# A change to a kernel

A Trainium2 kernel in raw Bass for eight cores. Each change is traced through the code before it is run; then its result is given, and at the end why.

## The inputs

From the reference program:

~~~python
kernel_name = 'mk_cond_seq_d2_seqx_r2_253ef5'
~~~

The reference program's inputs, by name, type and shape, before any split over the cores:

~~~text
x: float32 [4, 1024, 512]
itok_B_34_63: int32 [4]
fside_Bx16xSxS_0: float32 [4, 16, 1024, 1024]
condB_theta: float32 [4]
condB_phi: float32 [4]
mask_Bx1xSxS_bk0: bool [4, 1, 1024, 1024]
L0_cond_W_ada: float32 [512, 1024]
L0_cond_b_ada: float32 [1024]
L0_cond_Wq: float32 [512, 512]
L0_cond_bq: float32 [512]
L0_cond_Wk: float32 [512, 512]
L0_cond_bk: float32 [512]
L0_cond_Wv: float32 [512, 512]
L0_cond_bv: float32 [512]
L0_cond_Wo: float32 [512, 512]
L0_cond_bo: float32 [512]
L0_cond_W1: float32 [512, 2048]
L0_cond_b1: float32 [2048]
L0_cond_W2: float32 [2048, 512]
L0_cond_b2: float32 [512]
L0_cond_g2: float32 [512]
L0_cond_beta2: float32 [512]
~~~

## The kernel

This version passes the check below. Parts that the changes do not touch are left out, as marked.

~~~python
import math
import numpy as np
import concourse.bass as bass
from concourse import mybir
from concourse.alu_op_type import AluOpType as ALU
ACT = mybir.ActivationFunctionType
F32 = mybir.dt.float32
F32R = mybir.dt.float32r
BF16 = mybir.dt.bfloat16
U8 = mybir.dt.uint8
I32 = mybir.dt.int32
CORES = 8
P = 128
B, S, D, H, F = 4, 1024, 512, 16, 2048
SHARE = CORES // B
OWN = S // SHARE
CH = 512
NC = S // CH
DH = D // H
KT = D // P
FT = F // P
GH = P // DH
NG = H // GH
NT = OWN // P
NK = S // P
UNITS = NG * NT
STEPS = UNITS * GH
HALVES = 2 * UNITS
HALF = D // 2
TERMS = 3
RING = 13
PROJ = 1 + NC
# ... lines 33 to 39 left out
GELU = 1.702
LAG = 2
NU = 4
# ... lines 43 to 49 stand in the diff
def wait_if(eng, sem, value):
    if value > 0:
        eng.wait_ge(sem, value)
class Memory:
# ... lines 54 to 59 left out
    def put(self, place, name, shape, dt=F32):
        return self.nc.alloc_sbuf_tensor_at(name, shape, dt, offset=self.base + place)
# ... lines 62 to 64 left out
def build_program(nc, io):
    mem = Memory(nc)
    new, put = mem.new, mem.put
    ident = new("ident", [P, P])
# ... lines 69 to 92 left out
    at_q, at_k = mem.room(8 * KB), [mem.room(8 * KB) for _ in range(2)]
    at_v, at_ring = mem.room(16 * KB), mem.room(RING * 4 * KB)
    at_probT, at_mask, at_c = mem.room(32 * KB), mem.room(8 * KB), mem.room(16 * KB)
# ... lines 96 to 99 left out
    wqk = [put(at_wqk + p * 4 * KB, f"wqk{p}", [P, 2, KT, P], F32R) for p in range(2)]
    wqk_raw = put(at_wraw, "wqk_raw", [P, 2, KT, P])
# ... lines 102 to 107 left out
    xin = [put(at_probT + (16 + 8 * c) * KB, f"xin{c}", [P, NK // 2, D]) for c in range(NC)]
    xfull = [put(at_stage + r * 2 * KB, f"xfull{r}", [P, CH]) for r in range(2)]
    wv_raw = put(at_k[1], "wv_raw", [P, KT, D])
    mask8 = put(at_q + 4 * KB, "mask8", [P, NT, S], U8)
    wv = [put(at_c + p * 8 * KB, f"wv{p}", [P, KT, D], F32R) for p in range(2)]
    bv = put(at_bv, "bv", [P, D])
    wo_raw = put(at_x[1] + 8 * KB, "wo_raw", [P, KT, D])
    wo = [put(a, f"wo{p}", [P, KT, D], F32R) for p, a in enumerate((at_k[0], at_wqk))]
    bo, b2 = (put(at_wraw + i * 2 * KB, n, [P, D]) for i, n in enumerate(("bo", "b2")))
    x2 = put(at_mask, "x2", [P, NT, D])
    hn = put(at_stage, "hn", [P, D])
    hfull = put(at_stage + 2 * KB, "hfull", [P, KT, P])
# ... lines 120 to 129 stand in the diff
    ps_x, ps_ctx = (nc.alloc_psum_tensor(n, [P, CH], F32) for n in ("ps_x", "ps_ctx"))
    ps_o = [ps_x, ps_x, ps_pT[0], ps_x]
    ps_u = [ps_pT[1], ps_ctx, ps_pT[0], ps_x]
    sem = nc.alloc_semaphore
    cond_loaded, bv_loaded, wv_loaded, mask_loaded = (sem(n) for n in ("cond_loaded", "bv_loaded", "wv_loaded", "mask_loaded"))
    ada_loaded = [sem(f"ada_loaded{kt}") for kt in range(KT)]
    x_loaded = [sem(f"x_loaded{i}") for i in range(NK // 2)]
    wqk_loaded, wo_loaded, rows_loaded = (sem(n) for n in ("wqk_loaded", "wo_loaded", "rows_loaded"))
    bias_loaded = [sem(f"bias_loaded{r}") for r in range(RING)]
    w_loaded = [sem(f"w_loaded{r}") for r in range(WRING)]
    out_stored = sem("out_stored")
    ident_step, cond_step, ang_ready, sin_done, cexp_done, silu_done = (sem(n) for n in (
        "ident_step", "cond_step", "ang_ready", "sin_done", "cexp_done", "silu_done"))
    eps_set, mom_done, std_done, nmr_done, ln_step, xn_own, xn_other = (sem(n) for n in (
        "eps_set", "mom_done", "std_done", "nmr_done", "ln_step", "xn_own", "xn_other"))
# ... lines 145 to 151 stand in the diff
    pT_ready = sem("pT_ready")
    pT_out = [sem(f"pT_out{h}") for h in range(2)]
    rinv_done, rb_turned, rbT_out, pv_done, cn_done, c_hi, c_lo, poison_done = (sem(n) for n in (
        "rinv_done", "rb_turned", "rbT_out", "pv_done", "cn_done", "c_hi", "c_lo", "poison_done"))
    wo_hi, wo_lo, o_mm, x2_done, ln2_step, mom2_done, std2_done, hn_done = (sem(n) for n in (
        "wo_hi", "wo_lo", "o_mm", "x2_done", "ln2_step", "mom2_done", "std2_done", "hn_done"))
    hT_ready, h_aff, h_late, h_hi, h_lo = (sem(n) for n in ("hT_ready", "h_aff", "h_late", "h_hi", "h_lo"))
    w_hi, w_lo, u_mm, sig_done, u_done, u_hi, u_lo = (sem(n) for n in ("w_hi", "w_lo", "u_mm", "sig_done", "u_done", "u_hi", "u_lo"))
    b1s_done, nsin_done, x2b_done, y_mm, y_done, cos_done, rot_done, out_done = (sem(n) for n in (
        "b1s_done", "nsin_done", "x2b_done", "y_mm", "y_done", "cos_done", "rot_done", "out_done"))
# ... lines 162 to 168 stand in the diff
    for a, first in ((2, 7), (3, 15)):
# ... lines 170 to 184 stand in the diff
    def bias_of(n):
        a, i = divmod(n, PROJ)
        return bqs[:, a:a + 1] if i == 0 else bk[:, a:a + 1]
    def proj_bank(n):
        return early_bank[("proj", n)][:] if n < PROJ else ps_x[:]
    def turned_unit(g):
        w = g // 2 - 1
        return w if 0 <= w < UNITS else None
# ... lines 193 to 198 left out
    C_LAG = 6
    AHEAD = WRING - LAG + 1
    ROTATE_AT = range(4, 4 + 2 * NT, 2)
    EARLY_T = 2
    block = nc.Block()
    with block:
        @block.sync
        def _(sp):
            def load_x(i):
                c, r = divmod(i, NK // 4)
                sp.dma_start(xin[c][:, 2 * r:2 * r + 2, :], io["x"][:, 2 * i:2 * i + 2, :]).then_inc(x_loaded[i], 16)
            def load_wqk(a):
                if a:
                    sp.wait_ge(wq_lo, a)
                    sp.wait_ge(wk_lo, a)
                sp.dma_start(wqk_raw[:], io["wqk"][a]).then_inc(wqk_loaded, 16)
            def load_bias(s):
                un, j = divmod(s, GH)
                a, t = divmod(un, NT)
                if s >= RING:
                    sp.wait_ge(pT_ready, 2 * (s - RING + 1))
                sp.dma_start(row[s % RING][:], io["bias"][a * GH + j, t * P:(t + 1) * P, :]).then_inc(bias_loaded[s % RING], 16)
            def load_w(f):
                r = f % WRING
                if f >= WRING:
                    sp.wait_ge(w_lo, f - WRING + 1)
# ... lines 225 to 231 stand in the diff
            load_x(0)
            load_x(1)
            for kt in range(KT):
                sp.dma_start(ada[:, kt], io["W_ada"][kt * P:(kt + 1) * P, :]).then_inc(ada_loaded[kt], 16)
# ... lines 236 to 238 left out
            sp.dma_start(wv_raw[:], io["Wv"]).then_inc(wv_loaded, 16)
            sp.dma_start(mask8[:], io["mask"]).then_inc(mask_loaded, 16)
            sp.dma_start(bv[:], io["bv"].partition_broadcast(P)).then_inc(bv_loaded, 16)
# ... lines 242 to 244 left out
            for s in range(GH, RING):
                load_bias(s)
            for g in range(HALVES):
                w = turned_unit(g)
                if w is not None:
                    for s in range(GH * w + 2 * (g % 2), GH * w + 2 * (g % 2) + 2):
                        if s + RING < STEPS:
# ... lines 252 to 263 stand in the diff
                load_w(f)
            for t in range(NT):
                sp.wait_ge(out_done, t + 1)
                sp.dma_start(io["out"][t * P:(t + 1) * P, :], out_sb[:, t, :]).then_inc(out_stored, 16)
            sp.wait_ge(out_stored, 16 * NT)
        @block.gpsimd
        def _(pool):
            pool.memset(ident[:], 0.0).then_inc(ident_step, 1)
            pool.wait_ge(ident_step, 1)
            pool.affine_select(out=ident[:], in_=ident[:], compare_op=ALU.not_equal, fill=1.0, base=0,
                               pattern=[[-1, P]], channel_multiplier=1).then_inc(ident_step, 1)
            pool.wait_ge(ident_step, 2)
            pool.tensor_copy(identr[:], ident[:]).then_inc(ident_step, 1)
# ... lines 277 to 282 stand in the diff
                cols = slice(t * P, (t + 1) * P)
                pool.tensor_tensor(ctx[1][:, a, cols], cn[:, w % NCN, :], ctx[0][:, a, cols].bitcast(F32), ALU.subtract).then_inc(c_lo, 1)
            def low_w(f):
                r = f % WRING
                pool.wait_ge(w_hi, f + 1)
                pool.tensor_tensor(w_part[r][1][:], w_raw[r][:], w_part[r][0][:].bitcast(F32), ALU.subtract).then_inc(w_lo, 1)
            for kt in range(KT):
                pool.wait_ge(wv_hi, kt + 1)
                pool.tensor_tensor(wv[1][:, kt], wv_raw[:, kt], wv[0][:, kt].bitcast(F32), ALU.subtract).then_inc(wv_lo, 1)
            for s in range(STEPS):
                un, j = divmod(s, GH)
                if j == 0 and un < NT:
                    pool.wait_ge(mask_done, un + 1)
                pool.wait_ge(bias_loaded[s % RING], 16 * (s // RING + 1))
                pool.tensor_tensor(row[s % RING][:], row[s % RING][:], maskneg[:, un % NT, :], ALU.add).then_inc(mask_added, 1)
# ... lines 298 to 314 stand in the diff
                pool.tensor_tensor(x2[:, t, :], x2[:, t, :], b2[:], ALU.add).then_inc(x2b_done, 1)
        @block.tensor
        def _(pe):
            def project(n, lo, hi):
                a, i = divmod(n, PROJ)
                c = max(i - 1, 0)
                if lo == 0:
                    pe.wait_ge(wk_lo if i else wq_lo, a + 1)
                todo = [(kt, x, y) for kt in range(KT) for x, y in SPLIT]
                for m in range(lo, hi):
# ... lines 325 to 327 left out
                    mm = pe.matmul(proj_bank(n), wqk[x][:, min(i, 1), kt, :], xT[c][y][:, kt, :], start=(m == 0), stop=(m == len(todo) - 1))
                if hi == len(todo):
                    mm.then_inc(proj_mm, 1)
            def values_of(i):
                c, r = divmod(i, NK // 2)
                for kt in range(KT):
                    if i == 0:
                        pe.wait_ge(wv_lo, kt + 1)
                    for x, y in SPLIT:
# ... lines 337 to 350 stand in the diff
                a, t = divmod(un, NT)
                if g % (2 * NT) == 0:
                    pe.wait_ge(proj_lo, PROJ * (a + 1))
# ... lines 354 to 363 left out
            def turn(s):
                pe.wait_ge(exp_done, s + 1)
                for half in range(2):
                    wait_if(pe, pT_out[half], s)
                    for m in range(NK // 2):
                        kt = half * (NK // 2) + m
                        tr = pe.transpose(ps_pT[half][:, m * P:(m + 1) * P], row[s % RING][:, kt * P:(kt + 1) * P], ident[:])
                    tr.then_inc(pT_ready, 1)
            def turn_rb(w):
                pe.wait_ge(rinv_done, w + 1)
                if w == 0:
                    pe.wait_ge(v_done, NK)
                wait_if(pe, cn_done, w)
                for j in range(GH):
                    tr = pe.matmul(ps_ctx[j * DH:(j + 1) * DH, P:2 * P], rinv[:, w % 2, j:j + 1].to_broadcast([P, DH]), ident[:], start=True, stop=True)
                    tr.then_inc(rb_turned, 1)
            def context(w, tiles):
                a = w // NT
                if 0 in tiles:
                    pe.wait_ge(pT_out[0], GH * (w + 1))
                    pe.wait_ge(v_done, NK)
# ... lines 385 to 392 left out
                if NK - 1 in tiles:
                    mm.then_inc(pv_done, 1)
            def output(t):
                if t == 0:
                    pe.wait_ge(proj_lo, PROJ * NG)
                elif t == 2:
                    for half in range(2):
                        pe.wait_ge(pT_out[half], STEPS)
                else:
                    pe.wait_ge(x2_done, t - (t > 2))
                for kt in range(KT):
# ... lines 404 to 410 stand in the diff
                        mm = pe.matmul(ps_o[t][:], ctx[x][:, kt, t * P:(t + 1) * P], wo[y][:, kt, :], start=False,
                                       stop=(kt == KT - 1 and x == 1), skip_group_check=True)
                mm.then_inc(o_mm, 1)
            def turn_h(t):
                pe.wait_ge(hn_done, t + 1)
                pe.wait_ge(max_done, STEPS)
                for kt in range(KT):
                    tr = pe.transpose(ps_s[t][:, kt * P:(kt + 1) * P], hn[:, kt * P:(kt + 1) * P], ident[:])
                tr.then_inc(hT_ready, 1)
            def keep_warm(n):
                for _ in range(n):
                    pe.transpose(ps_pT[0][:, 0:P], ident[:], ident[:])
            pe.wait_ge(ident_step, 3)
            keep_warm(WARM_X)
# ... lines 425 to 441 stand in the diff
            project(1, 0, PROJ_MM)
            pe.wait_ge(proj_lo, 1)
# ... lines 444 to 456 stand in the diff
                if g < HALVES:
                    scores(g)
                for i in V_AT.get(g, ()):
# ... lines 460 to 466 stand in the diff
                if w1 is not None:
                    turn(GH * w1 + 2 * half)
                if w2 is not None:
                    context(w2, range(half * NK // 2, (half + 1) * NK // 2))
                if w1 is not None:
                    turn(GH * w1 + 2 * half + 1)
                if g in PROJ_AT:
                    n, lo, hi = PROJ_AT[g]
                    if lo == 0:
                        if n == PROJ:
                            pe.wait_ge(v_done, NK)
                        pe.wait_ge(proj_lo, n)
# ... lines 479 to 484 stand in the diff
                    pe.wait_ge(w_lo, f + 1)
                    wait_if(pe, u_done, f - len(ps_u) + 1)
                if lo == 0 and f < len(ps_u):
                    pe.wait_ge(*((pT_out[1], STEPS), (cn_done, UNITS), (x2_done, NT - 1), (x2_done, NT))[f])
                pe.wait_ge(h_lo, hi)
                for kt in range(KT):
                    for x, y in SPLIT:
                        mm = pe.matmul(ps_u[f % len(ps_u)][:, cols], w_part[r][x][:, 0, kt * P:(kt + 1) * P], hT[y][:, kt, cols],
                                       start=(kt == 0 and x + y == 0), stop=(kt == KT - 1 and x == 1))
                if hi == NT:
                    mm.then_inc(u_mm, 1)
            def second(f, t):
                if t == 0:
                    pe.wait_ge(u_lo, f + 1)
                for x, y in SPLIT:
# ... lines 500 to 527 stand in the diff
            eng.wait_ge(pT_ready, 2 * s + half + 1)
            wait_if(eng, pv_done, un - 1)
            do(probT[un % 2][:, j, half * (NK // 2):(half + 1) * (NK // 2), :],
               ps_pT[half][:].rearrange("p (m q) -> p m q", q=P)).then_inc(pT_out[half], 1)
        @block.vector
        def _(dve):
# ... lines 534 to 575 left out
            def normalise_x(i):
# ... lines 577 to 579 left out
                if c:
                    for k in range(2):
                        m = 2 * i + k
                        dve.scalar_tensor_tensor(out=nmr[:, m:m + 1], in0=mom[:, m, 0:1], scalar=-1.0, in1=rstd[:, m:m + 1],
                                                 op0=ALU.mult, op1=ALU.mult).then_inc(nmr_done, 1)
                    return
                for k in range(2):
                    m = 2 * i + k
                    dve.tensor_scalar(xin[c][:, 2 * r + k, :], xin[c][:, 2 * r + k, :], mom[:, m, 0:1], rstd[:, m:m + 1],
                                      ALU.subtract, ALU.mult).then_inc(xn_own, 1)
            def parts_own(kt):
                dve.wait_ge(xfull_done, kt + 1)
                dve.tensor_copy(xT[0][0][:, kt, :], xfull[kt % 2][:]).then_inc(x_hi, 1)
                dve.wait_ge(x_hi, kt + 1)
                dve.tensor_tensor(xT[0][1][:, kt, :], xfull[kt % 2][:], xT[0][0][:, kt, :].bitcast(F32), ALU.subtract).then_inc(x_lo, 1)
            def low_other(kt):
                dve.wait_ge(x_hi, KT + kt + 1)
# ... lines 597 to 605 stand in the diff
            def low_w(f):
                r = f % WRING
                dve.wait_ge(w_hi, f + 1)
                dve.tensor_tensor(w_part[r][1][:], w_raw[r][:], w_part[r][0][:].bitcast(F32), ALU.subtract).then_inc(w_lo, 1)
            def low_proj(n):
                dve.wait_ge(proj_hi, n + 1)
                dve.scalar_tensor_tensor(out=part_of(n, 1), in0=proj_bank(n), scalar=bias_of(n), in1=part_of(n, 0).bitcast(F32),
                                         op0=ALU.add, op1=ALU.subtract).then_inc(proj_lo, 1)
            def add_bv(i):
                dve.wait_ge(v_mm, i + 1)
                if i == 0:
                    dve.wait_ge(bv_loaded, 16)
                dve.tensor_tensor(vst[:, i, :], early_bank[("v", i)][:], bv[:], ALU.add).then_inc(v_done, 1)
# ... lines 619 to 624 left out
            dve.tensor_tensor(turn_[:], trig[:], turn_[:], ALU.mult).then_inc(silu_done, 1)
# ... lines 626 to 632 left out
            dve.tensor_scalar(bqs[:], bq, SC, None, ALU.mult).then_inc(bqs_done, 1)
# ... lines 634 to 652 left out
            add_bv(0)
            low_other(0)
            add_bv(1)
            for kt in range(1, KT):
                low_other(kt)
# ... lines 658 to 665 stand in the diff
                keys = slice(half * CH, (half + 1) * CH)
                dve.wait_ge(qk_done, g + 1)
                if half == 0:
                    dve.wait_ge(mask_added, s + 1)
                    dve.tensor_tensor_reduce(row[s % RING][:, keys], ps_s[j][:], row[s % RING][:, keys], -1.0, 3.0e38, ALU.add,
# ... lines 671 to 679 left out
            def finish_context(w):
                dve.wait_ge(pv_done, w + 1)
                dve.wait_ge(rbT_out, w + 1)
                wait_if(dve, c_lo, w - NCN + 1)
                dve.tensor_tensor(cn[:, w % NCN, :], ps_ctx[:, 0:P], rbT[:], ALU.mult).then_inc(cn_done, 1)
            def out_of(s, half):
                if not on_act(s, half):
                    copy_out(dve, dve.tensor_copy, s, half)
# ... lines 688 to 692 left out
            def residual(t):
                dve.wait_ge(o_mm, t + 1)
                dve.wait_ge(rows_loaded, 16 * 2)
                dve.wait_ge(mask_added, STEPS)
                if t == 0:
                    first_head = negmax[:, 0:GH * NT].rearrange("p (t j) -> p t j", j=GH)[:, :, 0]
                    dve.tensor_scalar(poison[:], first_head, -MASKED, 0.0, ALU.mult, ALU.mult).then_inc(poison_done, 1)
                    dve.wait_ge(poison_done, 1)
                dve.scalar_tensor_tensor(out=x2[:, t, :], in0=ps_o[t][:], scalar=poison[:, t:t + 1], in1=bo[:], op0=ALU.add, op1=ALU.add
                                         ).then_inc(x2_done, 1)
                dve.wait_ge(x2_done, t + 1)
                ln2_link(dve.bn_stats(stats2[:, t, :], x2[:, t, :]))
                dve.bn_aggr(mom2[:, t, :], stats2[:, t, :]).then_inc(mom2_done, 1)
            def normalise_h(t):
                dve.wait_ge(std2_done, t + 1)
                ln2_link(dve.reciprocal(rstd2[:, t:t + 1], rstd2[:, t:t + 1]))
                wait_if(dve, hT_ready, t)
                dve.tensor_scalar(hn[:], x2[:, t, :], mom2[:, t, 0:1], rstd2[:, t:t + 1], ALU.subtract, ALU.mult).then_inc(hn_done, 1)
            def low_h(t):
# ... lines 712 to 720 stand in the diff
                    dve.tensor_scalar(hfull[:, kt, :], ps_s[t][:, kt * P:(kt + 1) * P], g2[:, kt:kt + 1], beta2[:, kt:kt + 1],
                                      ALU.mult, ALU.add).then_inc(h_late, 1)
# ... lines 723 to 730 stand in the diff
                softmax_in(g, 1)
                if w1 is not None:
                    out_of(GH * w1 + 2 * half, 1)
                    if half == 1:
                        inverse(w1)
# ... lines 736 to 770 stand in the diff
            def add_sine(t, yv, ov, m, e):
                sn = (trig[:, 0, 2 + m:3 + m], nsin[:, m:m + 1])[e]
                return dve.scalar_tensor_tensor(out=ov[:, :, m, e], in0=yv[:, :, m, 1 - e], scalar=sn,
                                                in1=ov[:, :, m, e], op0=ALU.mult, op1=ALU.add)
# ... lines 775 to 782 left out
            for f in range(FT):
# ... lines 784 to 787 left out
                dve.scalar_tensor_tensor(out=uf[f % 2][:], in0=ps_u[f % len(ps_u)][:], scalar=b1[:, f:f + 1], in1=sig[f % 2][:],
                                         op0=ALU.add, op1=ALU.mult).then_inc(u_done, 1)
                dve.wait_ge(u_hi, f + 1)
                dve.tensor_tensor(u[f % NU][1][:], uf[f % 2][:], u[f % NU][0][:].bitcast(F32), ALU.subtract).then_inc(u_lo, 1)
                if WRING <= f + AHEAD < FT:
# ... lines 793 to 799 stand in the diff
                    dve.scalar_tensor_tensor(out=ov[:, :, m, :], in0=yv[:, :, m, :], scalar=trig[:, 1, 2 + m:3 + m],
                                             in1=ov[:, :, m, :], op0=ALU.mult, op1=ALU.add).then_inc(y_done, 1)
# ... lines 802 to 806 left out
            for t in range(NT):
                finish(t)
        @block.scalar
        def _(act):
            def root_x(i):
                act.wait_ge(mom_done, i + 1)
                act.activation(rstd[:, 2 * i:2 * i + 2], mom[:, 2 * i:2 * i + 2, 1], ACT.Sqrt, bias=eps[:, 0:1]).then_inc(std_done, 1)
# ... lines 814 to 820 stand in the diff
                act.copy(wqk[0][:, 1], wqk_raw[:, 1]).then_inc(wk_hi, 1)
            def high_proj(n):
                act.wait_ge(proj_mm, n + 1)
                if n == 0:
                    act.wait_ge(bqs_done, 1)
                if n == PROJ + 1:
                    act.wait_ge(wv_lo, KT)
                act.activation(part_of(n, 0), proj_bank(n), ACT.Identity, bias=bias_of(n)).then_inc(proj_hi, 1)
            def turn_mask(t):
                if t == 0:
                    act.wait_ge(mask_loaded, 16)
                act.activation(maskneg[:, t, :], mask8[:, t, :], ACT.Copy, scale=MASKED).then_inc(mask_done, 1)
            def normal_x(m):
                act.wait_ge(nmr_done, m - NK // 2 + 1)
                act.activation(xin[1][:, m - NK // 2, :], xin[1][:, m - NK // 2, :], ACT.Identity,
                               scale=rstd[:, m:m + 1], bias=nmr[:, m:m + 1]).then_inc(xn_other, 1)
            def full_own(kt):
                act.wait_ge(xT_ready, kt + 1)
                wait_if(act, x_lo, kt - 1)
                act.activation(xfull[kt % 2][:], ps_s[kt][:], ACT.Identity, scale=scale1[:, kt:kt + 1], bias=shift[:, kt:kt + 1]
                               ).then_inc(xfull_done, 1)
            def parts_other(kt):
                act.wait_ge(xT_ready, KT + kt + 1)
                act.activation(ps_s[kt][:], ps_s[kt][:], ACT.Identity, scale=scale1[:, kt:kt + 1], bias=shift[:, kt:kt + 1]
                               ).then_inc(xfull_done, 1)
                act.wait_ge(xfull_done, KT + kt + 1)
# ... lines 847 to 884 left out
            def out_of(s):
                for half in range(2):
                    if on_act(s, half):
                        copy_out(act, act.copy, s, half)
            def rb_out(w):
                act.wait_ge(rb_turned, GH * (w + 1))
                wait_if(act, cn_done, w)
                act.copy(rbT[:], ps_ctx[:, P:2 * P]).then_inc(rbT_out, 1)
            def high_context(w):
                a, t = divmod(w, NT)
                act.wait_ge(cn_done, w + 1)
                if w == 0:
# ... lines 897 to 915 stand in the diff
                act.activation(rstd2[:, t:t + 1], mom2[:, t, 1:2], ACT.Sqrt, bias=eps[:, 0:1]).then_inc(std2_done, 1)
            def affine_h(t):
                act.wait_ge(hT_ready, t + 1)
                wait_if(act, h_lo, t)
                for kt in range(KT):
                    aff = act.activation(hfull[:, kt, :], ps_s[t][:, kt * P:(kt + 1) * P], ACT.Identity,
# ... lines 922 to 928 stand in the diff
                act.copy(hT[0][:, :, t * P:(t + 1) * P], hfull[:]).then_inc(h_hi, 1)
            for g in range(HALVES):
                half = g % 2
                w0, w1 = g // 2, turned_unit(g)
                if half == 0 and w1 is not None:
                    exponential(GH * w1 + 2)
                    if weighted_unit(g) is not None:
                        rb_out(weighted_unit(g))
# ... lines 937 to 941 left out
                if half == 1:
                    if w1 is not None:
                        out_of(GH * w1 + 2)
                    exponential(GH * w0)
                    exponential(GH * w0 + 1)
                    if w1 is not None:
                        out_of(GH * w1 + 3)
                if g in PROJ_AT and PROJ_AT[g][2] == PROJ_MM:
                    high_proj(PROJ_AT[g][0])
                if g in WQ_AT:
# ... lines 952 to 985 stand in the diff
            def cosines(t):
                act.wait_ge(x2b_done, t + 1)
                act.wait_ge(pv_done, UNITS)
                for m in range(2):
                    mul = act.activation(out_sb[:, t, :].rearrange("p (g m e) -> p g m e", m=2, e=2)[:, :, m, :],
                                         x2[:, t, :].rearrange("p (g m e) -> p g m e", m=2, e=2)[:, :, m, :], ACT.Copy,
                                         scale=trig[:, 1, 2 + m:3 + m])
                mul.then_inc(cos_done, 1)
            for f in range(FT):
# ... lines 995 to 998 left out
                act.activation(sig[f % 2][:], ps_u[f % len(ps_u)][:], ACT.Sigmoid, scale=GELU, bias=b1s[:, f:f + 1]).then_inc(sig_done, 1)
                act.wait_ge(u_done, f + 1)
                wait_if(act, y_mm, NT * (f - NU + 1))
                act.copy(u[f % NU][0][:], uf[f % 2][:]).then_inc(u_hi, 1)
                if WRING <= f + AHEAD < FT:
                    split_w(f + AHEAD)
def kernel(**inputs):
# ... lines 1006 to 1034 left out
    io = {n: nc.dram_tensor(f"in_{n}", a.shape, mybir.dt.from_np(a.dtype), kind="ExternalInput").ap() for n, a in arrays[0].items()}
    io["out"] = nc.dram_tensor("out", [OWN, D], F32, kind="ExternalOutput").ap()
# ... lines 1037 to 1043 left out
~~~

## The check

Each version is built for the chip and then run in the instruction-level simulator with its race detector on. The run must end, and the outputs must be finite and agree with the reference within bounds. A version can fail by a data race, a semaphore race, a deadlock, NaN or inf, wrong values, a read of memory that it has not written, or a refusal by the build. The simulator fills memory that was never written with NaN and refuses most reads of bytes that still belong to an earlier tile.

## Change 1, to the kernel above

~~~diff
--- before.py
+++ after.py
@@ -43,7 +43,7 @@
 WRING = 4
 NCN = 4
 ADA_W = DH
-WARM_X, WARM_PROJ = 43, 10
+WARM_X, WARM_ADA, WARM_PROJ = 58, 6, 14
 KB = 1024
 PARAMS = (("freq", HALF // P), ("turns", 2), ("b_ada", 2 * KT), ("bq", NG), ("bk", NG), ("b1", FT), ("g2", KT), ("beta2", KT))
 SPLIT = ((0, 0), (0, 1), (1, 0))
@@ -120,10 +120,11 @@
     hT = [put(at_probT + p * 8 * KB, f"hT{p}", [P, KT, OWN], F32R) for p in range(2)]
     w_raw = [put(at_x[1] + r * 4 * KB, f"w_raw{r}", [P, 2, D]) for r in range(WRING)]
     w_part = [[put(a + p * 4 * KB, f"w_part{r}_{p}", [P, 2, D], F32R) for p in range(2)]
-              for r, a in enumerate((at_k[1], at_q, at_probT + 16 * KB, at_probT + 24 * KB))]
-    u = [[put(at_ring + (2 * r + p) * 2 * KB, f"u{r}_{p}", [P, OWN], F32R) for p in range(2)] for r in range(NU)]
-    sig = [put(at_ring + (2 * NU + r) * 2 * KB, f"sig{r}", [P, OWN]) for r in range(2)]
-    uf = [put(at_ring + (2 * NU + 2 + r) * 2 * KB, f"uf{r}", [P, OWN]) for r in range(2)]
+              for r, a in enumerate((at_ring, at_ring + 8 * KB, at_k[1], at_q))]
+    at_u = at_ring + 16 * KB
+    u = [[put(at_u + (2 * r + p) * 2 * KB, f"u{r}_{p}", [P, OWN], F32R) for p in range(2)] for r in range(NU)]
+    sig = [put(at_u + (2 * NU + r) * 2 * KB, f"sig{r}", [P, OWN]) for r in range(2)]
+    uf = [put(at_u + (2 * NU + 2 + r) * 2 * KB, f"uf{r}", [P, OWN]) for r in range(2)]
     out_sb = put(at_v, "out_sb", [P, NT, D])
     ps_s = [nc.alloc_psum_tensor(f"ps_s{j}", [P, CH], F32) for j in range(GH)]
     ps_pT = [nc.alloc_psum_tensor(f"ps_pT{r}", [P, CH], F32) for r in range(2)]
@@ -145,7 +146,7 @@
     ada_mm, ada_copied, ada_turned, ada_done, bqs_done = (sem(n) for n in ("ada_mm", "ada_copied", "ada_turned", "ada_done", "bqs_done"))
     xT_ready, xfull_done, x_hi, x_lo = (sem(n) for n in ("xT_ready", "xfull_done", "x_hi", "x_lo"))
     wv_hi, wv_lo, v_mm, v_done = (sem(n) for n in ("wv_hi", "wv_lo", "v_mm", "v_done"))
-    wq_hi, wk_hi, wq_lo, wk_lo = (sem(n) for n in ("wq_hi", "wk_hi", "wq_lo", "wk_lo"))
+    wq_scaled, wq_hi, wk_hi, wq_lo, wk_lo = (sem(n) for n in ("wq_scaled", "wq_hi", "wk_hi", "wq_lo", "wk_lo"))
     proj_mm, proj_hi, proj_lo = (sem(n) for n in ("proj_mm", "proj_hi", "proj_lo"))
     mask_done, mask_added, qk_done, half_done, max_done, exp_done = (sem(n) for n in (
         "mask_done", "mask_added", "qk_done", "half_done", "max_done", "exp_done"))
@@ -162,7 +163,7 @@
     SC = 1.0 / math.sqrt(DH)
     EARLY = [("proj", 0), ("proj", 1), ("v", 0), ("v", 1), ("v", 2), ("v", 3), ("proj", 2)]
     TURN_AT = 4
-    V_AT = {0: (4, 5), 1: (6, 7)}
+    V_AT = {0: (5,), 1: (6, 7)}
     early_bank = {("proj", 0): ps_x, ("proj", 1): ps_ctx, ("v", 0): ps_x, ("v", 1): ps_ctx, ("v", 2): ps_x,
                   ("v", 3): ps_ctx, ("proj", 2): ps_x, ("v", 4): ps_ctx, ("v", 5): ps_x, ("v", 6): ps_ctx, ("v", 7): ps_x}
     PROJ_AT = {2: (3, 0, 12), 3: (4, 0, 6), 4: (4, 6, 12), 5: (5, 0, 6), 6: (5, 6, 12)}
@@ -170,15 +171,13 @@
         for i, (start, n) in enumerate(((first, 2), (first + 2, 3), (first + 5, 3))):
             for k in range(n):
                 PROJ_AT[start + k] = (PROJ * a + i, k * PROJ_MM // n, (k + 1) * PROJ_MM // n)
-    WQ_AT, WK_AT = {4: 2, 12: 3}, {6: 2, 15: 3}
-    WO_AT, WO_PIECES = 25, 5
+    WQ_AT, WK_AT = {4: 2, 12: 3}, {7: 2, 15: 3}
+    POOL_WQK_AT = {1: (12, 12), 2: (22, 26), 3: (38, 43)}
+    WO_AT, WO_LOAD_AT = 26, 23
     FIRST_O = UNITS - NT
     OUTPUT_AT = {2 * FIRST_O + 6: 0, 2 * FIRST_O + 8: 1}
     def on_act(s, half):
         return half == 0 or s % GH == 1
-    def wo_piece(x, i):
-        lo, hi = (i * KT * D // WO_PIECES // 2 * 2, (i + 1) * KT * D // WO_PIECES // 2 * 2)
-        return x[:].rearrange("p k n -> p (k n)")[:, lo:hi]
     def part_of(n, p):
         a, i = divmod(n, PROJ)
         return qp[a % 2][p][:] if i == 0 else kp[a % 2][p][:, (i - 1) * CH:i * CH]
@@ -225,7 +224,7 @@
                 elif r < 2:
                     sp.wait_ge(proj_mm, NG * PROJ)
                 else:
-                    sp.wait_ge(wo_lo, WO_PIECES)
+                    sp.wait_ge(wo_lo, KT)
                 sp.dma_start(w_raw[r][:], io["W12"][f]).then_inc(w_loaded[r], 16)
             sp.dma_start(tok_i[:], io["tok"]).then_inc(cond_loaded, 16)
             sp.dma_start(small["params"][:], io["params"]).then_inc(cond_loaded, 16)
@@ -252,12 +251,17 @@
                             load_bias(s + RING)
                 if g in (2, 8):
                     load_wqk(2 if g == 2 else 3)
-                if g == 23:
-                    sp.wait_ge(proj_mm, NG * PROJ)
-                    sp.dma_start(wo_raw[:], io["Wo"]).then_inc(wo_loaded, 16)
+                if WO_LOAD_AT <= g < WO_LOAD_AT + KT:
+                    i = g - WO_LOAD_AT
+                    if i == 0:
+                        sp.wait_ge(proj_mm, NG * PROJ)
+                    sp.dma_start(wo_raw[:, i], io["Wo"][:, i]).then_inc(wo_loaded, 16)
+                if g == WO_LOAD_AT + KT:
                     sp.wait_ge(wk_lo, NG)
+                    sp.wait_ge(wq_lo, NG)
                     for dst, n in ((bo, "bo"), (b2, "b2")):
                         sp.dma_start(dst[:], io[n].partition_broadcast(P)).then_inc(rows_loaded, 16)
+                if g == WO_LOAD_AT + KT + 1:
                     load_w(0)
                     load_w(1)
             for f in range(2, FT):
@@ -277,6 +281,12 @@
             def low_wk(a):
                 pool.wait_ge(wk_hi, a + 1)
                 pool.tensor_tensor(wqk[1][:, 1], wqk_raw[:, 1], wqk[0][:, 1].bitcast(F32), ALU.subtract).then_inc(wk_lo, 1)
+            def low_wq(a):
+                pool.wait_ge(wq_hi, a + 1)
+                pool.tensor_tensor(wqk[1][:, 0], wqk_raw[:, 0], wqk[0][:, 0].bitcast(F32), ALU.subtract).then_inc(wq_lo, 1)
+            def low_wo(kt):
+                pool.wait_ge(wo_hi, kt + 1)
+                pool.tensor_tensor(wo[1][:, kt], wo_raw[:, kt], wo[0][:, kt].bitcast(F32), ALU.subtract).then_inc(wo_lo, 1)
             def low_context(w):
                 pool.wait_ge(c_hi, w + 1)
                 a, t = divmod(w, NT)
@@ -298,17 +308,25 @@
                 if s == GH - 1:
                     pool.tensor_scalar(b1s[:], b1, GELU, None, ALU.mult).then_inc(b1s_done, 1)
                     pool.tensor_scalar(nsin[:], trig[:, 0, 2:4], -1.0, None, ALU.mult).then_inc(nsin_done, 1)
-                for g, a in WK_AT.items():
-                    if s == 2 * g + 12:
+                for a, (first, second) in POOL_WQK_AT.items():
+                    if s == first:
+                        low_wq(a)
+                    if s == second:
                         low_wk(a)
                 if j == 1 and un >= C_LAG:
                     low_context(un - C_LAG)
-            for w in range(UNITS - C_LAG, UNITS - 1):
+            for w in range(UNITS - C_LAG, FIRST_O):
                 low_context(w)
+            for kt in range(KT):
+                low_wo(kt)
+            low_context(UNITS - 4)
+            low_context(UNITS - 3)
             low_w(0)
+            low_context(UNITS - 2)
+            low_w(1)
             low_context(UNITS - 1)
-            for f in range(1, WRING):
-                low_w(f)
+            low_w(2)
+            low_w(3)
             for t in range(NT):
                 pool.wait_ge(hn_done, t + 1)
                 pool.wait_ge(rows_loaded, 16 * 2)
@@ -337,14 +355,20 @@
                         mm = pe.matmul(early_bank[("v", i)][:], xT[c][x][:, kt, r * P:(r + 1) * P], wv[y][:, kt, :],
                                        start=(kt == 0 and x + y == 0), stop=(kt == KT - 1 and x == 1))
                 mm.then_inc(v_mm, 1)
-            def turn_x(c, lo, hi):
-                for kt in range(lo, hi):
-                    if c:
-                        pe.wait_ge(xfull_done, kt + 1)
+            def turn_own(first):
+                for r in range(first, first + 2):
+                    pe.wait_ge(xn_own, r + 1)
+                    for kt in range(KT):
+                        tr = pe.transpose(ps_s[kt][:, r * P:(r + 1) * P], xin[0][:, r, kt * P:(kt + 1) * P], ident[:])
+                        if r == NK // 2 - 1:
+                            tr.then_inc(xT_ready, 1)
+            def turn_other():
+                for kt in range(KT):
+                    pe.wait_ge(xfull_done, kt + 1)
                     for r in range(NK // 2):
                         if kt == 0:
-                            pe.wait_ge(xn_other if c else xn_own, r + 1)
-                        tr = pe.transpose(ps_s[kt][:, r * P:(r + 1) * P], xin[c][:, r, kt * P:(kt + 1) * P], ident[:])
+                            pe.wait_ge(xn_other, r + 1)
+                        tr = pe.transpose(ps_s[kt][:, r * P:(r + 1) * P], xin[1][:, r, kt * P:(kt + 1) * P], ident[:])
                     tr.then_inc(xT_ready, 1)
             def scores(g):
                 un, half = divmod(g, 2)
@@ -404,7 +428,7 @@
                     for part in range(2):
                         pe.matmul(ps_o[t][:, kt * P:(kt + 1) * P], xT[0][part][:, kt, t * P:(t + 1) * P], identr[:],
                                   start=(kt == 0 and part == 0), stop=False, skip_group_check=True)
-                pe.wait_ge(wo_lo, WO_PIECES)
+                pe.wait_ge(wo_lo, KT)
                 pe.wait_ge(c_lo, FIRST_O + t + 1)
                 for kt in range(KT):
                     for x, y in SPLIT:
@@ -425,17 +449,19 @@
             pe.wait_ge(silu_done, 4)
             quarter = 2 * D // NG
             for kt in range(KT):
+                if kt == 1 or kt == 2:
+                    keep_warm(WARM_ADA)
+                if kt == 2 or kt == 3:
+                    turn_own(2 * (kt - 2))
                 pe.wait_ge(ada_loaded[kt], 16)
                 for m in range(NG):
                     mm = pe.matmul(ps_x[m * ADA_W:(m + 1) * ADA_W, 0:quarter], silu[:, kt, :],
                                    ada[:, kt, m * quarter:(m + 1) * quarter], start=(kt == 0), stop=(kt == KT - 1))
             mm.then_inc(ada_mm, 1)
-            turn_x(0, 0, KT // 2)
             pe.wait_ge(ada_copied, 1)
             for m in range(2):
                 tr = pe.transpose(ps_ctx[:, m * P:(m + 1) * P], ada_row[:, m * P:(m + 1) * P], ident[:])
             tr.then_inc(ada_turned, 1)
-            turn_x(0, KT // 2, KT)
             keep_warm(WARM_PROJ)
             pe.wait_ge(ada_done, 1)
             project(0, 0, PROJ_MM)
@@ -444,13 +470,15 @@
             values_of(0)
             pe.wait_ge(proj_lo, 2)
             values_of(1)
-            turn_x(1, 0, KT)
+            turn_other()
             pe.wait_ge(v_done, 1)
             values_of(2)
             pe.wait_ge(v_done, 2)
             values_of(3)
             pe.wait_ge(v_done, 3)
             project(2, 0, PROJ_MM)
+            pe.wait_ge(v_done, 4)
+            values_of(4)
             for g in range(HALVES + 2):
                 w1, w2 = turned_unit(g), weighted_unit(g)
                 half = g % 2
@@ -460,7 +488,7 @@
                     if i == 5:
                         pe.wait_ge(proj_lo, PROJ)
                     else:
-                        pe.wait_ge(v_done, {4: 4, 6: 5, 7: 6}[i])
+                        pe.wait_ge(v_done, i - 1)
                     values_of(i)
                 if w2 is not None and half == 0:
                     turn_rb(w2)
@@ -479,6 +507,8 @@
                     project(n, lo, hi)
                 if g in OUTPUT_AT:
                     output(OUTPUT_AT[g])
+                if g == HALVES:
+                    turn_h(0)
             def hidden(f, lo, hi):
                 r, cols = f % WRING, slice(lo * P, hi * P)
                 if lo == 0:
@@ -500,28 +530,31 @@
                     mm = pe.matmul(ps_s[t][:], u[f % NU][x][:, t * P:(t + 1) * P], w_part[f % WRING][y][:, 1, :],
                                    start=(f == 0 and x + y == 0), stop=(f == FT - 1 and x == 1))
                 mm.then_inc(y_mm, 1)
-            turn_h(0)
+            turn_h(1)
             turn_rb(UNITS - 1)
             output(2)
             context(UNITS - 1, range(NK))
-            turn_h(1)
             hidden(0, 0, EARLY_T)
-            output(3)
             hidden(1, 0, EARLY_T)
             turn_h(2)
+            output(3)
             hidden(2, 0, EARLY_T)
             hidden(3, 0, EARLY_T)
             turn_h(3)
-            for f in range(FT + LAG):
-                if f < len(ps_u):
-                    hidden(f, EARLY_T, NT)
-                elif f < FT:
-                    hidden(f, 0, NT)
-                if LAG <= f < FT + LAG - 2:
+            for f in range(len(ps_u)):
+                hidden(f, EARLY_T, NT)
+                if f >= LAG:
                     for t in range(NT):
                         second(f - LAG, t)
+            for f in range(len(ps_u), FT - 1):
+                hidden(f, 0, NT)
+                for t in range(NT if f < FT - 2 else NT // 2):
+                    second(f - LAG, t)
+            hidden(FT - 1, 0, NT)
+            for t in range(NT // 2, NT):
+                second(FT - 2 - LAG, t)
             for t in range(NT):
-                for f in range(FT - 2, FT):
+                for f in range(FT - 3, FT):
                     second(f, t)
         def copy_out(eng, do, s, half):
             un, j = divmod(s, GH)
@@ -597,9 +630,7 @@
                 dve.tensor_tensor(xT[1][1][:, kt, :], ps_s[kt][:], xT[1][0][:, kt, :].bitcast(F32), ALU.subtract).then_inc(x_lo, 1)
             def low_wq(a):
                 dve.wait_ge(wq_hi, a + 1)
-                dve.scalar_tensor_tensor(out=wqk[1][:, 0].rearrange("p k n -> p (k n)"), in0=wqk_raw[:, 0].rearrange("p k n -> p (k n)"), scalar=SC,
-                                         in1=wqk[0][:, 0].rearrange("p k n -> p (k n)").bitcast(F32),
-                                         op0=ALU.mult, op1=ALU.subtract).then_inc(wq_lo, 1)
+                dve.tensor_tensor(wqk[1][:, 0], wqk_raw[:, 0], wqk[0][:, 0].bitcast(F32), ALU.subtract).then_inc(wq_lo, 1)
             def low_wk(a):
                 dve.wait_ge(wk_hi, a + 1)
                 dve.tensor_tensor(wqk[1][:, 1], wqk_raw[:, 1], wqk[0][:, 1].bitcast(F32), ALU.subtract).then_inc(wk_lo, 1)
@@ -658,8 +689,6 @@
             add_bv(2)
             add_bv(3)
             low_proj(2)
-            low_wq(1)
-            low_wk(1)
             def softmax_in(g, j):
                 un, half = divmod(g, 2)
                 s = GH * un + j
@@ -712,9 +741,6 @@
                 dve.wait_ge(h_hi, t + 1)
                 cols = slice(t * P, (t + 1) * P)
                 dve.tensor_tensor(hT[1][:, :, cols], hfull[:], hT[0][:, :, cols].bitcast(F32), ALU.subtract).then_inc(h_lo, 1)
-            def low_wo(i):
-                dve.wait_ge(wo_hi, i + 1)
-                dve.tensor_tensor(wo_piece(wo[1], i), wo_piece(wo_raw, i), wo_piece(wo[0], i).bitcast(F32), ALU.subtract).then_inc(wo_lo, 1)
             def affine_h(t):
                 dve.wait_ge(hT_ready, t + 1)
                 for kt in range(KT):
@@ -723,8 +749,8 @@
             for g in range(HALVES):
                 w1, w3 = turned_unit(g), finished_unit(g)
                 half = g % 2
-                if g == 1:
-                    add_bv(5)
+                if g == 0:
+                    add_bv(4)
                 if g == 2:
                     add_bv(7)
                 softmax_in(g, 0)
@@ -736,35 +762,31 @@
                 softmax_in(g, 2)
                 softmax_in(g, 3)
                 if g < 2:
-                    add_bv(4 + 2 * g)
+                    add_bv(5 + g)
                 if w1 is not None:
                     out_of(GH * w1 + 2 * half + 1, 1)
                 if w3 is not None:
                     finish_context(w3)
                 if g in PROJ_AT and PROJ_AT[g][2] == PROJ_MM:
                     low_proj(PROJ_AT[g][0])
-                if g in WQ_AT:
-                    low_wq(WQ_AT[g])
-                if 0 <= g - WO_AT < WO_PIECES:
-                    low_wo(g - WO_AT)
+                if g == HALVES - 1:
+                    residual(0)
             out_of(STEPS - 4, 1)
-            residual(0)
             out_of(STEPS - 3, 1)
             inverse(UNITS - 1)
+            normalise_h(0)
+            residual(1)
             out_of(STEPS - 2, 1)
-            normalise_h(0)
             out_of(STEPS - 1, 1)
             finish_context(UNITS - 2)
-            residual(1)
+            low_h(0)
             normalise_h(1)
-            low_h(0)
             residual(2)
+            low_h(1)
             finish_context(UNITS - 1)
             normalise_h(2)
-            low_h(1)
-            affine_h(2)
+            low_h(2)
             residual(3)
-            low_h(2)
             normalise_h(3)
             affine_h(3)
             low_h(3)
@@ -793,7 +815,7 @@
                     low_w(f + AHEAD)
             def finish(t):
                 dve.wait_ge(rot_done, t + 1)
-                dve.wait_ge(y_mm, NT * (FT - 2) + 2 * (t + 1))
+                dve.wait_ge(y_mm, NT * (FT - 3) + 3 * (t + 1))
                 yv = ps_s[t][:].rearrange("p (g m e) -> p g m e", m=2, e=2)
                 ov = out_sb[:, t, :].rearrange("p (g m e) -> p g m e", m=2, e=2)
                 for m in range(2):
@@ -814,7 +836,9 @@
             def high_wq(a):
                 act.wait_ge(wqk_loaded, 16 * (a + 1))
                 wait_if(act, proj_mm, PROJ * (a - 1) + 1 if a else 0)
-                act.activation(wqk[0][:, 0], wqk_raw[:, 0], ACT.Copy, scale=SC).then_inc(wq_hi, 1)
+                act.activation(wqk_raw[:, 0], wqk_raw[:, 0], ACT.Copy, scale=SC).then_inc(wq_scaled, 1)
+                act.wait_ge(wq_scaled, a + 1)
+                act.copy(wqk[0][:, 0], wqk_raw[:, 0]).then_inc(wq_hi, 1)
             def high_wk(a):
                 act.wait_ge(wqk_loaded, 16 * (a + 1))
                 wait_if(act, proj_mm, PROJ * a)
@@ -897,19 +921,19 @@
                     act.wait_ge(v_mm, NK)
                 act.copy(ctx[0][:, a, t * P:(t + 1) * P], cn[:, w % NCN, :]).then_inc(c_hi, 1)
             def high_wo(i):
-                act.wait_ge(wo_loaded, 16)
+                act.wait_ge(wo_loaded, 16 * (i + 1))
                 act.wait_ge(qk_done, 2 * (UNITS - NT))
                 act.wait_ge(proj_mm, NG * PROJ)
-                act.copy(wo_piece(wo[0], i), wo_piece(wo_raw, i)).then_inc(wo_hi, 1)
+                act.copy(wo[0][:, i], wo_raw[:, i]).then_inc(wo_hi, 1)
             def split_w(f):
                 r = f % WRING
                 act.wait_ge(w_loaded[r], 16 * (f // WRING + 1))
                 if f >= WRING:
                     act.wait_ge(y_mm, NT * (f - WRING + 1))
                 elif r < 2:
+                    act.wait_ge(pT_ready, 2 * (RING * (STEPS // RING) + 2 * (r + 1)))
+                else:
                     act.wait_ge(qk_done, HALVES)
-                else:
-                    act.wait_ge(pv_done, UNITS)
                 act.copy(w_part[r][0][:], w_raw[r][:]).then_inc(w_hi, 1)
             def root_h(t):
                 act.wait_ge(mom2_done, t + 1)
@@ -922,7 +946,7 @@
                                          scale=g2[:, kt:kt + 1], bias=beta2[:, kt:kt + 1])
                 aff.then_inc(h_aff, 1)
             def high_h(t):
-                if t < 2:
+                if t < NT - 1:
                     act.wait_ge(h_aff, t + 1)
                 if t == 0:
                     act.wait_ge(pv_done, UNITS - 1)
@@ -952,34 +976,34 @@
                     high_wq(WQ_AT[g])
                 if g in WK_AT:
                     high_wk(WK_AT[g])
-                if 0 <= g - WO_AT < WO_PIECES:
+                if 0 <= g - WO_AT < KT:
                     high_wo(g - WO_AT)
             exponential(STEPS - 2)
             rb_out(UNITS - 2)
+            high_context(UNITS - 3)
             out_of(STEPS - 4)
-            high_context(UNITS - 3)
             exponential(STEPS - 1)
             out_of(STEPS - 3)
-            out_of(STEPS - 2)
             root_h(0)
             split_w(0)
+            out_of(STEPS - 2)
             out_of(STEPS - 1)
             high_context(UNITS - 2)
-            rb_out(UNITS - 1)
             affine_h(0)
             high_h(0)
             root_h(1)
-            high_context(UNITS - 1)
+            rb_out(UNITS - 1)
             split_w(1)
             affine_h(1)
             high_h(1)
+            high_context(UNITS - 1)
+            split_w(2)
             root_h(2)
-            split_w(2)
+            affine_h(2)
+            high_h(2)
+            split_w(3)
+            root_h(3)
             act.wait_ge(h_late, KT)
-            high_h(2)
-            root_h(3)
-            split_w(3)
-            act.wait_ge(h_late, 2 * KT)
             high_h(3)
             act.activation(quo[:], eps[:], ACT.Sigmoid)
             act.wait_ge(b1s_done, 1)
~~~

### Trace

Constants: GH=4, NG=4, NT=4, NK=8, UNITS=16, STEPS=64, HALVES=32, PROJ=3, FIRST_O=12, KT=4, FT=16.

**Step 1. The hunks in order.**
- Warm-up counts change (ps_pT[0] only).
- w_part moves to ring slots 0-3, at_k[1], at_q; u, sig, uf move 16 KB up the ring.
- A semaphore wq_scaled is added.
- V_AT drops value tile 4 from g=0.
- WK_AT, POOL_WQK_AT, WO_AT, WO_LOAD_AT change; wo_piece goes.
- SP: Wo is loaded as four DMAs on wo_loaded; bo/b2 at g=27; load_w(0), load_w(1) at g=28.
- Pool: low_wq, low_wo added; the tail is reordered.
- PE: turn_own inside the ada group; values_of(4) early; turn_h(0) at g=32; new tail order; the last three f are grouped.
- DVE: low_wq is a subtraction; low_wo is gone; add_bv and the tail are reordered; the finish count changes.
- ACT: in-place scaling of wqk_raw; new split_w waits; per-kt high_wo; a new tail.

**Step 2. Do the ring overlays free in time?** Rows are 4 KB. w_part[0] covers slots 0 and 1, last held by steps 52 and 53. `pT_ready, 2 * (RING * (STEPS // RING) + 2 * (r + 1))` gives 108 for r=0, after turn(53). For r=1 it gives 112, after turn(55), covering slots 2 and 3. u spans slots 4-7 (steps 56-59), sig slot 8 (60), uf slot 9 (61); the end is 16+16+4+4 = 40 KB of 52. Their writers need complete hidden outputs, which PE issues after turn(63), and matmuls complete in order. w_part[2] and [3] wait `qk_done, HALVES`, so all scores are done. The overlays close.

**Step 3. In-place wq scaling.** ACT writes wqk_raw[:,0], waits wq_scaled a+1, then copies it. The next load waits wq_lo a and wk_lo a. The subtraction now uses the scaled raw, so no SC is missing. The wq_lo increments pass from DVE (a=0) to Pool (a=1): Pool waits wq_hi 2, ACT waits wqk_loaded 32, SP waits wq_lo 1. Ordered.

**Step 4. Can Pool's wqk work deadlock?** a=1 at s=12: bias rows 0-12 load without a pT wait, but mask_done 4 is needed before project(3) at g=2. The turn_mask calls are left out, so their place is not seen. a=2, s=22: bias 22 needs turn(9), at PE g=6; project(6) starts at g=7. s=26: turn(13) is at g=8, project(7) at g=9; low_context(0) at s=25 needs unit 0, whose weighting is much earlier. a=3: s=38 needs turn(25) at g=14, project(9) is at g=15; s=43 needs turn(30) at g=17, and project(10) comes after turn(31) in that same g. SP's load_wqk(3) at g=8 follows the g=8 bias loads, so row 26 is present. No printed cycle.

**Step 5. Values.** v4 uses ps_ctx and waits v_done 4, so v3 is read out. v5 waits proj_lo 3 for ps_x; v6 waits v_done 5, v7 waits v_done 6. DVE adds 4, 5, 6, 7 in order. Closed by `pe.wait_ge(v_done, i - 1)`.

**Step 6. turn_own inside the ada loop.** It writes ps_s while the group is open in ps_x; the banks differ, so has_written bits stay. xT_ready rises once per kt at r=3, four in all. It needs xn_own 2, then 4, before ada_mm; DVE's calling order of normalise_x is left out, so a wait on ada_mm before it cannot be excluded. The x DMAs do come before ada's.

**Step 7. The Wo load.** SP at g=23, 24, 25, 26 issues
`sp.dma_start(wo_raw[:, i], io["Wo"][:, i]).then_inc(wo_loaded, 16)`.
Does anything make piece 1 wait until piece 0 has landed? Between them SP does the g=24 bias loads (steps 57 and 58), waiting pT_ready 90 and 92. Those come from PE turns, and no PE instruction that early waits on wo_loaded. Piece 2 is gated by pT_ready 94 and 96, piece 3 by 98 and 100, again unrelated to Wo. The only waits on wo_loaded are in ACT's high_wo from g=26: `act.wait_ge(wo_loaded, 16 * (i + 1))`. So pieces 0, 1 and 2 can be outstanding together when ACT waits for 16. The Trainium skill, in its DMA page on why a DMA increments its semaphore by 16, says that two in-flight DMAs sharing a semaphore let a wait for the earlier one pass on the later one's increments, and that completion is not FIFO per issuing engine. Value 16 can thus be met by piece 1's increments, and then wo_raw[:,0] is read unlanded. Values 32 and 48 have the same defect; only 64 is sound. Elsewhere this code uses x_loaded[i], ada_loaded[kt] and a slot semaphore for each ring entry; wqk_loaded is shared but each load waits for the previous set's parts. The old text had one Wo DMA. This suspicion stays open as a finding.

**Step 8. The remaining Wo path.** wo[1] overlays wqk; Pool waits wo_hi, ACT waits proj_mm 12. bo/b2 overlay wqk_raw after wk_lo 4 and wq_lo 4. w_raw[2] and [3] overlay wo_raw and wait wo_lo 4.

**Step 9. Tail deadlock.** output(0) at g=30 needs wo_lo 4 (ACT g=29) and c_lo 13. DVE residual(0) needs o_mm 1. At g=32 PE runs turn(60), turn(61), output(1), turn_h(0). The last needs hn_done 1, hence root_h(0), after ACT's out_of(61) and exponential(63); turn(61) is already issued. output(1) needs c_lo 14: ACT does high_context(13) early. turn_h(1) needs low_h(0) first, whose ACT part needs hT_ready 1 and pv_done 15, both earlier on PE. hidden(0) needs h_lo 2, reached after output(2) and rb_out(15), both issued. context(15) precedes hidden(1), which needs cn_done 16. output(3) needs c_lo 16, from high_context(15), before split_w(2). low_h(2) and residual(3) precede normalise_h(3). DVE's affine_h(3) writes hfull after h_hi 3. h_late KT matches one DVE affine. The order runs through.

**Step 10. y_mm counts.** Seconds 0-12 give 52: f=14 emits second(12) for t 0-1, and after hidden(15) t 2-3. Then three per t: finish waits 52+3(t+1), ending at 64. The split_w(15) wait of 48 is met at PE f=13. w_lo passes from Pool (4) to DVE (5) through PE's wait for w_lo 4 before second(0). Correct.

**Step 11. Weighing.** Overlays, tail order and counts hold. The sharing of wo_loaded by four unordered DMAs with partial waits is on every schedule a wait that different increments can meet, and its reader's data race is the consequence. Left-out DVE and mask order carry a smaller deadlock risk. The forecast is that the race detector reports wo_loaded; the doubt is whether it counts same-queue DMAs as ordered.

Verdict before the run: it fails with a semaphore race (chance of passing: 32 in 100).

### Result

The version failed with a semaphore race.

~~~text
SemaphoreRace: Activation (I-4924) waits for semaphore $113 wo_loaded >= 16, which can be met by SP (I-289) (incremented it to 16) and also by SP (I-299) (incremented it to 48): on hardware the wait may pass after either.
~~~

## Trying a fix

Step 7 found this fault: high_wo(0) waits for wo_loaded >= 16, which SP's I-289 (to 16) or I-299 (to 48) can meet while the Wo pieces are unordered. Each piece needs its own semaphore; one wait for 64 would give up splitting piece by piece.

~~~diff
--- before.py
+++ after.py
@@ -136,5 +136,6 @@
     ada_loaded = [sem(f"ada_loaded{kt}") for kt in range(KT)]
     x_loaded = [sem(f"x_loaded{i}") for i in range(NK // 2)]
-    wqk_loaded, wo_loaded, rows_loaded = (sem(n) for n in ("wqk_loaded", "wo_loaded", "rows_loaded"))
+    wqk_loaded, rows_loaded = (sem(n) for n in ("wqk_loaded", "rows_loaded"))
+    wo_loaded = [sem(f"wo_loaded{kt}") for kt in range(KT)]
     bias_loaded = [sem(f"bias_loaded{r}") for r in range(RING)]
     w_loaded = [sem(f"w_loaded{r}") for r in range(WRING)]
@@ -256,5 +257,5 @@
                     if i == 0:
                         sp.wait_ge(proj_mm, NG * PROJ)
-                    sp.dma_start(wo_raw[:, i], io["Wo"][:, i]).then_inc(wo_loaded, 16)
+                    sp.dma_start(wo_raw[:, i], io["Wo"][:, i]).then_inc(wo_loaded[i], 16)
                 if g == WO_LOAD_AT + KT:
                     sp.wait_ge(wk_lo, NG)
@@ -922,5 +923,5 @@
                 act.copy(ctx[0][:, a, t * P:(t + 1) * P], cn[:, w % NCN, :]).then_inc(c_hi, 1)
             def high_wo(i):
-                act.wait_ge(wo_loaded, 16 * (i + 1))
+                act.wait_ge(wo_loaded[i], 16)
                 act.wait_ge(qk_done, 2 * (UNITS - NT))
                 act.wait_ge(proj_mm, NG * PROJ)
~~~

Each Wo piece now has one DMA, one semaphore and one wait for its full 16, so no other piece can meet it. Three semaphores are added. wqk_loaded reloads only after the parts are read, and rows_loaded is waited on for its whole total. The remaining risk is a second race or a deadlock in the reordered tail, or a left-out use of wo_loaded. Chance of passing: 82 in 100.

The patched version passed the check.

The run confirms that the patched version passes in the simulator (it was not run on a chip). The patch cures the fault: only piece i can raise `wo_loaded[i]`, and the four loads and their piece-by-piece use stay as the change set them. It gives up nothing but three more semaphores. The forecast's "only after the parts are read" is wrong for `wqk_loaded`: `wq_lo` and `wk_lo` show that the low parts are written, so the raw set has been read.

## Why change 1 failed

The rule comes from the message and from the Trainium skill's DMA page: completion is not FIFO per issuing engine, and a wait for part of a semaphore's total can pass early while DMAs that share it are in flight. Before the change one Wo DMA and a wait for 16 protected these lines. By that page a chip could be harmed too: `act.copy(wo[0][:, i], wo_raw[:, i])` could read stale bytes, though an early piece may well have landed by then.

The trace in hindsight. The forecast before the first run was right, and step 7 decided it; its `pT_ready` values recount correctly (90, 92, 94, 96, 98, 100). Steps 4 and 6 rested partly on left-out lines (the `turn_mask` calls and DVE's order of `normalise_x`); step 3's first `low_wq` and step 9's place of `context(14)` do too. The patched version keeps all of that code and passed, so those deadlock doubts are settled for the simulator only. The closing doubt, whether the checker counts same-queue DMAs as ordered, is settled by the message: it does not count their completion increments as ordered.

To carry over. When one DMA is split into several on one semaphore, check each wait for less than the full total: unless every increment that the wait does not count is ordered after the wait or after the increments that it counts, give each piece its own semaphore or wait for the full total.
